# A change to a kernel

A Trainium2 kernel in raw Bass. Each change is traced through the code before it is run; then its result is given, and at the end why.

## The inputs

From the reference program:

~~~python
kernel_name = 'mk_perceiver_d2_seqx_r4_950e23'
~~~

The reference program's inputs, by name, type and shape:

~~~text
x: float32 [8, 64, 512]
ctx_512: float32 [8, 1601, 128]
L0_xattn_Wq: float32 [512, 512]
L0_xattn_Wkv_expand: float32 [1024, 128]
L0_xattn_Wout: float32 [512, 512]
L0_attn_w_qkv: float32 [512, 1536]
L0_attn_w_proj: float32 [512, 512]
L0_ffn_Wg: float32 [2, 512, 8]
L0_ffn_bg: float32 [2, 8]
L0_ffn_Wup: float32 [6, 512, 256]
L0_ffn_bup: float32 [6, 256]
L0_ffn_Wsw: float32 [6, 256, 256]
L0_ffn_bsw: float32 [6, 256]
L0_ffn_Wdn: float32 [6, 256, 512]
L0_ffn_bdn: float32 [6, 512]
L0_ffn_Wsu: float32 [512, 512]
L0_ffn_bsu: float32 [512]
L0_ffn_Wsa: float32 [256, 256]
L0_ffn_bsa: float32 [256]
L0_ffn_Wsd: float32 [512, 512]
L0_ffn_bsd: float32 [512]
L1_xattn_Wq: float32 [2048, 512]
L1_xattn_w_kc_q: float32 [16, 128, 384]
L1_xattn_w_kc_kv: float32 [16, 128, 128]
L1_xattn_W_qr: float32 [16, 384, 64]
L1_xattn_W_kr: float32 [16, 128, 64]
L1_xattn_Wo: float32 [512, 2048]
L1_attn_W_in: float32 [4384, 512]
L1_attn_conv_w: float32 [2304, 4]
L1_attn_conv_b: float32 [2304]
L1_attn_dt_bias: float32 [32]
L1_attn_A_log: float32 [32]
L1_attn_D_param: float32 [32]
L1_attn_norm_w: float32 [2048]
L1_attn_W_out: float32 [512, 2048]
L1_ffn_gate_w: float32 [512, 8]
L1_ffn_Wg: float32 [8, 512, 256]
L1_ffn_Wu: float32 [8, 512, 256]
L1_ffn_Wd: float32 [8, 256, 512]
L1_ffn_A: float32 [8, 512, 16]
L1_ffn_B: float32 [8, 16, 512]
~~~

## The kernel

This version passes the check below. Parts that the changes do not touch are left out, as marked.

~~~python
from contextlib import ExitStack
import numpy as np
import concourse.bass as bass
from concourse import mybir
F32 = mybir.dt.float32
F32R = mybir.dt.float32r
BF16 = mybir.dt.bfloat16
ALU = mybir.AluOpType
ACT = mybir.ActivationFunctionType
AX_X = mybir.AxisListType.X
P = 128
B, S, H = 8, 64, 512
T = B * S
FT = H // P
G = T // P
CTX, CD = 1601, 128
NH, HD = 16, 32
# ... lines 18 to 21 left out
XH, XQ, XR = 16, 384, 64
QT = XQ // P
KT = 13
LASTK = CTX - (KT - 1) * P
# ... lines 26 to 30 left out
MASKED = -1e30
CHUNK = 8 * P
def stream_plan():
    half = CHUNK // 2
    plan = [("A", (CHUNK,) + (half,) * FT + (CHUNK, CHUNK), 1),
# ... lines 36 to 42 stand in the diff
    return plan
def plan_starts():
    starts, n = {}, 0
    for stage, widths, reps in stream_plan():
        starts.setdefault(stage, n)
        n += len(widths) * reps
# ... lines 49 to 56 left out
CONSTANTS, CONSTANT_COLS = offsets([
    ("ident", P), ("mean", P), ("rope", P), ("causal", P), ("batch", P), ("upto", P), ("after", P),
    ("cos_b", S), ("sin_b", S), ("cos_q", QT * S), ("sin_q", QT * S),
    ("lower", NE * NE), ("select", NE * P), ("select_lora", P)])
SMALLS, SMALL_COLS = offsets([
# ... lines 62 to 64 left out
def shape_constants():
    c = np.zeros((P, CONSTANT_COLS), np.float32)
    def put(name, a):
        first, width = CONSTANTS[name]
# ... lines 69 to 92 left out
    put("cos_q", tiles(np.cos(fq)))
    put("sin_q", tiles(np.sin(fq) * sign_q))
# ... lines 95 to 102 left out
def lay_out(i):
    def tile(w, k, m):
        return w[k * P:(k + 1) * P, m * P:(m + 1) * P]
    def rows(a):
        return np.concatenate([a, np.zeros((P - a.shape[0], a.shape[1]), a.dtype)]) if a.shape[0] < P else a
    chunks = []
    def chunk(*tiles):
        chunks.append(np.concatenate(tiles, axis=1))
    wq, wkv, wo = i["L0_xattn_Wq"].T, i["L0_xattn_Wkv_expand"].T, i["L0_xattn_Wout"].T
# ... lines 112 to 125 left out
    def up_c(e):
        w, o = (i["L0_ffn_Wup"][e], 0) if e < GATED else (i["L0_ffn_Wsu"], 2 * (e - GATED))
        for m in range(2):
            chunk(*[tile(w, k, o + m) for k in range(FT)])
    def sw_c(e):
        w = i["L0_ffn_Wsw"][e] if e < GATED else i["L0_ffn_Wsa"]
        chunk(*[tile(w, k, m) for m in range(2) for k in range(2)])
    def down_c(e):
        w = i["L0_ffn_Wdn"][e] if e < GATED else i["L0_ffn_Wsd"][(e - GATED) * FF:(e - GATED + 1) * FF]
        for m in range(0, FT, 2):
            chunk(*[tile(w, k, n) for n in (m, m + 1) for k in range(2)])
    for _ in range(2):
# ... lines 138 to 140 left out
        for e in range(1, NE):
            sw_c(e)
            if e < NE - 1:
                up_c(e + 1)
            down_c(e - 1)
# ... lines 146 to 155 stand in the diff
    chunk(lat(0))
    for h in range(1, XH):
        chunk(lat(h), *out(h - 1))
    chunk(*out(XH - 1))
    w = i["L1_attn_W_in"].T
    four = lambda m: [tile(w, k, m) for k in range(FT)]
    chunk(*four(2 * IT), *four(2 * IT + 1))
    for m in range(0, IT, 2):
        chunk(*four(IT + m), *four(IT + m + 1))
        chunk(*four(m), *four(m + 1))
    wo = i["L1_attn_W_out"].T
    for k in range(0, IT, 2):
        chunk(*[tile(wo, n, m) for n in (k, k + 1) for m in range(FT)])
    lora_a = i["L1_ffn_A"].transpose(1, 0, 2).reshape(H, NE * LORA)
    lora_b = i["L1_ffn_B"].reshape(NE * LORA, H)
    chunk(*[tile(lora_a, k, 0) for k in range(FT)])
    wide = lambda w: chunk(*[tile(w, k, m) for m in range(2) for k in range(FT)])
    deep = lambda w: chunk(*[tile(w, k, m) for m in range(FT) for k in range(2)])
    wide(i["L1_ffn_Wg"][0])
# ... lines 175 to 181 left out
    widths = [w for _, body, reps in stream_plan() for _ in range(reps) for w in body]
# ... lines 183 to 185 left out
    def put(name, a):
        first, width = SMALLS[name]
# ... lines 188 to 213 left out
def perceiver_stack(nc, x_in, ctx_first, ctx_in, weights, small_in, constants_in, rope_k_in, x_out):
    starts = plan_starts()
    last_stage = LAST_STAGE
    with ExitStack() as held:
        def sb(name, shape, dt=F32, scope=None):
            return (scope or held).enter_context(nc.sbuf_tensor(name, shape, dt))
        def sem(name):
            return held.enter_context(nc.semaphore(name))
# ... lines 222 to 229 left out
        big = sb("big", [P, B * XH * S])
        psum = held.enter_context(nc.psum_tensor("psum", [P, 8, 512], F32))
        def bank(k):
            return psum[:, k, :]
        def by_batch(ap):
            return ap.rearrange("p (b s) -> p b s", s=S)
        def over_batches(ap):
            return ap.unsqueeze(1).broadcast_to([P, B, S])
        def constant(name, rows=P):
            first, width = CONSTANTS[name]
            return const[0:rows, first:first + width]
        def small_at(name, rows=P):
            first, width = SMALLS[name]
            return small[0:rows, first:first + width]
        ln_scope = ExitStack()
        xn = sb("xn", [P, 2, FT, T], F32R, ln_scope)
# ... lines 246 to 265 left out
        with ExitStack() as scope:
# ... lines 267 to 274 left out
            mid = sb("mid", [P, 2, T], F32, scope)
            mid_pairs = sb("mid_pairs", [P, 2, 2, 2, T], F32R, scope)
            mid_pair = mid_pairs[:, 0, :, :, :]
            lora_h = sb("lora_h", [P, T], F32, scope)
# ... lines 279 to 285 stand in the diff
        with ExitStack() as scope:
            conv_in = sb("conv_in", [P, 2, B, S + CONV_K - 1], F32, scope)
            conv_acc = sb("conv_acc", [P, 2, T], F32, scope)
            bc_t = sb("bc_t", [P, 2, T], F32, scope)
# ... lines 290 to 332 left out
        chunk_used = sem("chunk_used")
# ... lines 334 to 353 left out
        first, second = sem("first"), sem("second")
        hid_in, hid_high, hid_low = sem("hid_in"), sem("hid_high"), sem("hid_low")
        silu_done, mid_step = sem("silu_done"), sem("mid_step")
        mid_high, mid_low = sem("mid_high"), sem("mid_low")
        lora_done, lora_in = sem("lora_done"), sem("lora_in")
        mixed_out = sem("mixed_out")
# ... lines 360 to 368 stand in the diff
        kv_step = sem("kv_step")
        values_high, values_split = sem("values_high"), sem("values_split")
        keys_t, keys_high, keys_low = sem("keys_t"), sem("keys_high"), sem("keys_low")
        qu_high, qu_low = sem("qu_high"), sem("qu_low")
# ... lines 373 to 401 left out
        def run_region(eng, region, step):
            _, n0, at0, widths, reps = region
            ats = [at0 + P * sum(widths[:j]) for j in range(len(widths))]
            if reps == 1:
                for j, w in enumerate(widths):
                    step(n0 + j, (n0 + j) // 2, ats[j], (n0 + j) % 2, w)
                return
            first = 0
            if n0 == 0:
                for j, w in enumerate(widths):
                    step(j, 0, ats[j], j % 2, w)
                first = 1
            with eng.Fori(first, reps) as i:
                for j, w in enumerate(widths):
                    step(n0 + j + i * len(widths), (n0 + j) // 2 + i * (len(widths) // 2),
                         ats[j] + i * (sum(widths) * P), (n0 + j) % 2, w)
# ... lines 418 to 424 left out
        def quarter_part(q, part):
            at = (q % 2) * (CHUNK // 2)
            return wpair[:, 1 - q // 2, part, at:at + CHUNK // 2]
        def quarter_free(n):
            first = n - starts["C"]
            return starts["C"] - 1 + first // 2 if first < 4 else n - 3
        def loads_before(n):
            return 2 * 5 * NE // 2 if n >= starts["D1"] else 0
        REGIONS = [r for r in chunk_regions() if STAGES.index(r[0][0]) <= STAGES.index(last_stage)]
        def weight(slot, part, t, rows=P):
            return wpair[0:rows, slot, part, t * P:(t + 1) * P]
        @block.sync
        def _(sp):
# ... lines 438 to 441 left out
            def load(n, _, at, slot, width):
                if not unslotted(n):
                    sp.wait_ge(chunk_split, n - 1)
                sp.dma_start(landing[:, slot, 0:width],
# ... lines 446 to 452 stand in the diff
                if region[0] == "C":
                    for j in range(5 * NE):
                        n, at, half = region[1] + j, region[2] + P * (CHUNK // 2) * j, CHUNK // 2
                        sp.wait_ge(chunk_split, quarter_free(n))
                        sp.dma_start(quarter(landing, quarter_of(n)),
                                     weights[at:at + P * half].rearrange("(p n) -> p n", p=P)
# ... lines 459 to 465 stand in the diff
                        sp.dma_start(kv[:, :, :], ctx_in[bass.ds(b, 1)].rearrange("a p k d -> (a p) k d")
                                     ).then_inc(ctx_loaded, 16)
            sp.wait_ge(x_ready, 4 * (STAGES.index(last_stage) + 1))
            sp.dma_start(x_out, x[:, :, :]).then_inc(stored, 16)
            sp.wait_ge(stored, 16)
        @block.gpsimd
        def _(pool):
            def split(n, use, _, slot, width):
                pool.wait_ge(chunk_in[slot], 16 * (use - loads_before(region[1])) + 16)
# ... lines 475 to 477 left out
                pool.tensor_scalar(wpair[:, slot, 0, 0:width], landing[:, slot, 0:width], 1.0, 1.0,
                                   ALU.mult, ALU.mult).then_inc(chunk_high, 1)
# ... lines 480 to 483 left out
            def context_steps(b, buffer, reused):
                half = CD // 2
                cos, sin = rope_k[:, 0, :, :], rope_k[:, 1, :, :]
                pool.wait_ge(ctx_loaded, 16 * b + 16)
                pool.tensor_tensor(kv_turn[:, :, 0:half], kv[:, :, half:CD], sin[:, :, 0:half], ALU.mult)
                pool.tensor_tensor(kv_turn[:, :, half:CD], kv[:, :, 0:half], sin[:, :, half:CD],
                                   ALU.mult).then_inc(kv_step, 1)
                yield
                pool.wait_ge(kv_step, 3 * b + 1)
                pool.tensor_tensor(kv[:, :, :], kv[:, :, :], cos, ALU.mult).then_inc(kv_step, 1)
                yield
                pool.wait_ge(kv_step, 3 * b + 2)
                pool.tensor_tensor(kv[:, :, :], kv[:, :, :], kv_turn[:, :, :], ALU.add).then_inc(kv_step, 1)
                yield
                pool.wait_ge(kv_step, 3 * b + 3)
                if reused:
                    pool.wait_ge(context_sum, 4 * b - 4)
                pool.sem_inc(pool_started, 1)
                pool.tensor_scalar(kv_pair[:, buffer, 0, :, :], kv[:, :, :], 1.0, 1.0, ALU.mult, ALU.mult
                                   ).then_inc(values_high, 1)
                yield
                pool.wait_ge(values_high, b + 1)
                pool.tensor_tensor(kv_pair[:, buffer, 1, :, :], kv[:, :, :],
                                   kv_pair[:, buffer, 0, :, :].bitcast(F32), ALU.subtract
                                   ).then_inc(values_split, 1)
                yield
# ... lines 510 to 529 left out
            for region in REGIONS:
                if region[0] == "C":
                    for j in range(5 * NE):
                        split_quarter(region[1] + j)
                    continue
                if region[0] == "E" and region[1] == starts["E"] + 1:
                    _, n0, at0, widths, reps = region
                    def split_chunk(i, j):
                        split(n0 + 2 * i + j, (n0 + j) // 2 + i, at0, (n0 + j) % 2, widths[j])
# ... lines 539 to 541 left out
                    with pool.Fori(0, reps - 1) as i:
                        split_chunk(i, 1)
                        split(n0 + 2 + 2 * i, n0 // 2 + 1 + i, at0, n0 % 2, widths[0])
                        pool.wait_ge(decay_sum, 4 * i + 4)
                        decays_low(i + 1)
                    split_chunk(reps - 1, 1)
                    continue
# ... lines 549 to 561 stand in the diff
                        whole(context_steps(2 * i + j, j, True))
        CB, DB, EB, FB = starts["C"], starts["D1"], starts["E"], starts["F"]
        D3B = starts["D3"]
        BB = starts["B"]
        A_OUT, B_OUT, E_OUT = 1 + FT, BB + 2 + 2 * FT, EB + 1 + IT
# ... lines 567 to 581 left out
        def context_groups(k, last):
# ... lines 583 to 585 left out
            before = [("exps", q) for q in range(3)] + order
# ... lines 587 to 592 left out
        def _(pe):
            def product(out, w, act, start=False, stop=False):
                pe.matmul(out, w(0), act(0), start=start, stop=False)
                pe.matmul(out, w(0), act(1), start=False, stop=False)
                return pe.matmul(out, w(1), act(0), start=False, stop=stop)
            def tokens(pair, k):
                return lambda part: pair[:, part, k, :]
            def tile_of(slot, t):
                return lambda part: weight(slot, part, t)
            def chunk_ready(n):
                pe.wait_ge(chunk_split, n + 1)
# ... lines 604 to 622 left out
            def wide(slot, first_tile, act, out, kts=FT, close=True, norm=None):
                for k in range(kts):
                    if norm is not None:
                        pe.wait_ge(ln_low, 4 * norm + k + 1)
                    mm = product(out, tile_of(slot, first_tile + k), tokens(act, k),
                                 start=k == 0, stop=close and k == kts - 1)
                return mm
            TURNED = (1, 2)
            def attention_tile(u, h0, mask, rope, ahead):
# ... lines 632 to 635 left out
                for h in range(HPT):
                    rows = slice(h * HD, (h + 1) * HD)
# ... lines 638 to 677 left out
            def out_projection(n0, tiles):
                pe.wait_ge(heads_low, tiles)
                for c in range(2):
                    chunk_ready(n0 + c)
                    slot = (n0 + c) % 2
                    wide(slot, 0, heads_out, bank(2 * c)).then_inc(out_done, 1)
                    wide(slot, FT, heads_out, bank(2 * c + 1)).then_inc(chunk_used, 1)
# ... lines 685 to 694 left out
            def project(n, slot, k_bank, norm=None):
                chunk_ready(n)
                return wide(slot, 0, xn, bank(k_bank), norm=norm).then_inc(chunk_used, 1)
# ... lines 698 to 705 left out
            if runs("B"):
# ... lines 707 to 716 left out
                def queries_and_keys(f, first):
                    for side in range(2):
                        if first:
                            pe.wait_ge(v_in, G + side + 1)
# ... lines 721 to 758 left out
            def two_tiles(n, slot, act, first_bank, signal, kts=FT, norm=None):
                chunk_ready(n)
                wide(slot, 0, act, bank(first_bank), kts, norm=norm).then_inc(signal, 1)
                wide(slot, kts, act, bank(first_bank + 1), kts).then_inc(chunk_used, 1)
# ... lines 763 to 814 left out
            for p in range(2 if runs("C") else 0):
# ... lines 816 to 828 left out
                        second_products(p, e)
                    if e < NE - 1:
                        up_tiles(p, e + 1)
                    down_products(p, e - 1)
# ... lines 833 to 879 stand in the diff
                    for k in range(4 * part, min(4 * part + 4, KT)):
                        rows = P if k < KT - 1 else LASTK
                        at = (k - 4 * part) * P
                        mm = pe.transpose(bank(k_bank)[:, at:at + rows], kv[0:rows, k, :],
                                          constant("ident", rows)[:, 0:rows])
                    mm.then_inc(keys_t, 1)
                def score_row(i, k, r):
# ... lines 887 to 891 left out
                    for c in range(4):
                        pe.wait_ge(exp_done, 6 * unit + 3 * r + (1, 1, 2, 3)[c])
                        product(bank(c)[:, 0:402],
# ... lines 895 to 897 left out
                def turn_exp(i, k, q, k_bank):
                    if q == 0:
                        pe.wait_ge(exp_done, 6 * (8 * i + k) + 9)
                    for t in range(2 * q, min(2 * q + 2, KT)):
                        rows = P if t < KT - 1 else LASTK
# ... lines 903 to 907 left out
                def add_values(i, k, q):
# ... lines 909 to 917 left out
                    for t in range(2 * q, min(2 * q + 2, KT)):
                        rows = P if t < KT - 1 else LASTK
                        cols = slice((t % 2) * 256, (t % 2) * 256 + 256)
                        mm = product(bank(6)[:, 0:256],
                                     lambda part, t=t, rows=rows: kv_pair[0:rows, buffer, part, t, :],
                                     lambda part, rows=rows, cols=cols: expo_t[0:rows, q % 4, part, cols],
# ... lines 924 to 926 left out
                def units(i, last):
                    for k in range(8):
                        unit, batch = 8 * i + k, turned_batch(i, k, last)
                        groups = iter(context_groups(k, last))
                        def turn():
# ... lines 932 to 964 left out
                pe.wait_ge(q_lat_in, XH + 1)
# ... lines 966 to 991 left out
                pe.wait_ge(context_done, 4 * B + 1)
# ... lines 993 to 1002 left out
            if runs("E"):
                layer_norm(4)
                chunk_ready(EB)
                wide(EB % 2, 0, xn, bank(0), norm=4).then_inc(bc_done, 1)
                wide(EB % 2, FT, xn, bank(1)).then_inc(chunk_used, 1)
# ... lines 1008 to 1084 left out
            if runs("F"):
                layer_norm(5)
                chunk_ready(FB)
                wide(FB % 2, 0, xn, bank(7), norm=5).then_inc(chunk_used, 1)
# ... lines 1089 to 1114 left out
        def _(act):
            def layer_norm(k):
# ... lines 1117 to 1124 left out
                for f in range(FT):
                    act.wait_ge(ln_normal, 4 * k + f + 1)
                    act.copy(xn[:, 0, f, :], xc[:, f, :]).then_inc(ln_high, 1)
# ... lines 1128 to 1130 left out
            def values_in(stage):
                for g in range(G):
                    act.wait_ge(v_done, G * stage + g + 1) if stage == 0 or g < G - 1 else act.wait_ge(chunk_used, BB + 2)
                    act.copy(v_tok[:, g, :], bank(g)).then_inc(v_in, 1)
            def attention_tile(u, f, ahead):
# ... lines 1136 to 1141 left out
                def turned_in(h):
                    act.wait_ge(prob_turned, HPT * u + h + 1)
                    act.copy(prob_t[:, h % 2, :, :].rearrange("p g k -> p (g k)"), bank(1 + h % 2)).then_inc(prob_in, 1)
# ... lines 1145 to 1166 left out
            def spread_copies(first_spread, count, first_bank, targets):
                for e in range(count):
                    act.wait_ge(spread, first_spread + e + 1)
                    act.copy(targets(e), bank(first_bank(e))).then_inc(spread_in, 1)
            def gate_exps(p, steps):
                act.wait_ge(logits, p + 1)
                act.copy(w_rows[:, :], bank(4)[0:NE, :]).then_inc(logits_in, 1)
                act.wait_ge(gate_step, GATE_0[p] + steps)
# ... lines 1175 to 1190 left out
            def middle_high(p, e):
                expert = NE * p + e
                if expert >= 2:
                    before = c_chunks(*divmod(expert - 2, NE))[2]
                    act.wait_ge(chunk_used, before + 2)
                for m in range(2):
                    act.wait_ge(mid_step, 4 * expert + m + 3)
                    act.copy(mid_pairs[:, e % 2, 0, m, :], mid[:, m, :]).then_inc(mid_high, 1)
            if runs("C"):
                layer_norm(2)
                for p in range(2):
# ... lines 1202 to 1211 left out
                        middle_high(p, e)
                    for m in range(FT if p == 0 else 0):
                        act.wait_ge(second_in, m + 1)
                        act.copy(xn[:, 0, m, :], sq[:, m, :]).then_inc(second_high, 1)
            if runs("D"):
# ... lines 1217 to 1241 stand in the diff
                    at, width = 512 * part, min(512, CTX - 512 * part)
                    act.copy(kv_t[:, buffer, 0, at:at + width], bank(k_bank)[:, 0:width]).then_inc(keys_high, 1)
                    if part == 3:
                        act.copy(kv_t[:, buffer, 0, CTX:CTX + 1], bank(k_bank)[:, width - 1:width]
                                 ).then_inc(keys_high, 1)
                def unit_queries(i, k):
                    act.copy(q_pair[:, k % 2, 0, :], big[:, bass.ds(256 * (8 * i + k), 256)]).then_inc(qu_high, 1)
# ... lines 1249 to 1259 left out
                def exp_t_in(i, k, q, k_bank):
                    act.wait_ge(exp_t, 7 * (8 * i + k) + q + 1)
                    rows, width = (P, 512) if q < 6 else (LASTK, 256)
                    act.copy(expo_t[0:rows, q % 4, 0, 0:width], bank(k_bank)[0:rows, 0:width]
                             ).then_inc(exp_t_high, 1)
                def units(i, last):
                    for k in range(8):
                        batch = turned_batch(i, k, last)
                        groups = iter(context_groups(k, last))
                        def turned_in(count):
                            for _ in range(count):
                                kind, q, k_bank, _ = next(groups)
# ... lines 1272 to 1293 left out
                        act.copy(out_c[:, :], bank(6)[:, 0:256]).then_inc(context_in, 1)
# ... lines 1295 to 1298 left out
                act.wait_ge(q_lat_in, XH + 1)
# ... lines 1300 to 1314 left out
                def latents_in(h, buffer):
# ... lines 1316 to 1319 left out
                    act.copy(lat_pair[:, buffer, 0, :], bank(buffer)).then_inc(lat_high, 1)
                act.wait_ge(context_done, 4 * B + 1)
# ... lines 1322 to 1333 left out
            if runs("E"):
# ... lines 1335 to 1337 left out
                def conv_input(m, earlier):
                    if earlier is not None:
                        act.wait_ge(conv_step, earlier)
                    act.copy(conv_in[:, m, :, CONV_K - 1:], by_batch(bank(m))).then_inc(xs_copied, 1)
# ... lines 1342 to 1414 left out
        def _(dve):
            def low(out, value, high):
                return dve.tensor_tensor(out, value, high.bitcast(F32), ALU.subtract)
# ... lines 1418 to 1532 left out
            def gate_c(p):
                first_b, _ = SMALLS["c_gate_bias"]
# ... lines 1535 to 1563 left out
            def hidden_low(p, e):
                expert = NE * p + e
                for m in range(2):
                    dve.wait_ge(hid_high, 2 * expert + m + 1)
                    low(hid_pair[:, 1, m, :], hid[:, m, :], hid_pair[:, 0, m, :]).then_inc(hid_low, 1)
            def products_c(p, e):
# ... lines 1570 to 1572 left out
                for m in range(2):
                    dve.wait_ge(silu_done, 2 * expert + m + 1)
                    dve.tensor_tensor(mid[:, m, :], act_o[:, m, :], hid[:, m, :], ALU.mult).then_inc(mid_step, 1)
            def weighted_c(p, e):
                expert = NE * p + e
                for m in range(2):
                    dve.wait_ge(mid_step, 4 * expert + m + 1)
                    dve.tensor_tensor(mid[:, m, :], mid[:, m, :], wide_w[:, e, :], ALU.mult).then_inc(mid_step, 1)
# ... lines 1581 to 1586 left out
            def middle(expert, e, other, down_before=None):
# ... lines 1588 to 1590 left out
                for m in range(2):
                    dve.wait_ge(silu_done, 2 * expert + m + 1)
                    dve.tensor_tensor(mid[:, m, :], act_o[:, m, :], other(m), ALU.mult).then_inc(mid_step, 1)
                for m in range(2):
                    dve.wait_ge(mid_step, 4 * expert + m + 1)
                    dve.tensor_tensor(mid[:, m, :], mid[:, m, :], wide_e, ALU.mult).then_inc(mid_step, 1)
# ... lines 1597 to 1601 left out
                for m in range(2):
                    dve.wait_ge(mid_high, 2 * expert + m + 1)
                    low(mid_pair[:, 1, m, :], mid[:, m, :], mid_pair[:, 0, m, :]).then_inc(mid_low, 1)
# ... lines 1605 to 1609 left out
            if runs("C"):
# ... lines 1611 to 1613 left out
                for p in range(2):
# ... lines 1615 to 1622 left out
                    for e in range(1, NE):
# ... lines 1624 to 1628 left out
                        if p and e == 2:
                            for m in range(FT):
                                dve.tensor_tensor(x[:, m, :], x[:, m, :], xc[:, m, :], ALU.add).then_inc(x_kept, 1)
                    last_chunk = CB + C_CHUNKS * (p + 1) - 1
                    for m in range(FT):
                        sum_ready(p, m, last_chunk)
                        if p == 0:
                            dve.tensor_tensor(sq[:, m, :], xc[:, m, :], bank(4 + m), ALU.add).then_inc(second_in, 1)
                            if m:
                                dve.wait_ge(second_high, m)
                                low(xn[:, 1, m - 1, :], sq[:, m - 1, :], xn[:, 0, m - 1, :]).then_inc(second_low, 1)
                        else:
                            dve.wait_ge(x_kept, m + 1)
                            add_tile(m, 4 + m)
                    if p == 0:
                        dve.wait_ge(second_high, FT)
                        low(xn[:, 1, FT - 1, :], sq[:, FT - 1, :], xn[:, 0, FT - 1, :]).then_inc(second_low, 1)
            if runs("D"):
# ... lines 1647 to 1676 stand in the diff
                    ins = low(kv_t[:, buffer, 1, at:at + width], bank(k_bank)[:, 0:width],
                              kv_t[:, buffer, 0, at:at + width])
                    if part == 3:
                        ins = low(kv_t[:, buffer, 1, CTX:CTX + 1], bank(k_bank)[:, width - 1:width],
                                  kv_t[:, buffer, 0, CTX:CTX + 1])
                    ins.then_inc(keys_low, 1)
                def unit_queries(i, k):
                    unit = 8 * i + k
                    dve.wait_ge(qu_high, unit + 1)
                    low(q_pair[:, k % 2, 1, :], big[:, bass.ds(256 * unit, 256)], q_pair[:, k % 2, 0, :]
                        ).then_inc(qu_low, 1)
                def half_max(i, k, r, half):
                    row = 2 * (8 * i + k) + r
                    dve.wait_ge(scored, 4 * row + 2 * half + 2)
                    dve.tensor_reduce(part_max[:, r, half:half + 1], psum[:, 2 * half:2 * half + 2, 0:402],
# ... lines 1692 to 1697 left out
                def row_scales(i, k):
                    unit = 8 * i + k
                    dve.wait_ge(exp_done, 6 * unit + 9)
                    dve.tensor_reduce(sums[:, 0, :], part_sum[:, k % 2, :, :], AX_X, ALU.add).then_inc(summed, 1)
# ... lines 1702 to 1704 left out
                    for r in range(2):
                        dve.tensor_scalar(diag[:, k % 2, r, :], constant("ident"), sums[:, 1, r:r + 1], float(H),
                                          ALU.mult, ALU.mult).then_inc(diagonal, 1)
                def exp_t_in(i, k, q, k_bank):
                    dve.wait_ge(exp_t_high, 7 * (8 * i + k) + q + 1)
                    rows, width = (P, 512) if q < 6 else (LASTK, 256)
                    low(expo_t[0:rows, q % 4, 1, 0:width], bank(k_bank)[0:rows, 0:width],
                        expo_t[0:rows, q % 4, 0, 0:width]).then_inc(exp_t_low, 1)
                def units(i, last):
                    for k in range(8):
                        unit, batch = 8 * i + k, turned_batch(i, k, last)
                        groups = iter(context_groups(k, last))
                        def turned_in(count):
                            for _ in range(count):
                                kind, q, k_bank, _ = next(groups)
# ... lines 1720 to 1740 left out
                        dve.tensor_tensor(big[:, bass.ds(256 * unit, 256)], out_c[:, :], bank(6)[:, 256:512],
                                          ALU.mult).then_inc(context_done, 1)
# ... lines 1743 to 1765 left out
                def latents_in(h, buffer):
                    dve.wait_ge(lat_high, h + 1)
                    low(lat_pair[:, buffer, 1, :], bank(buffer), lat_pair[:, buffer, 0, :]).then_inc(lat_low, 1)
# ... lines 1769 to 1776 left out
                for m in range(FT):
                    dve.wait_ge(d_out, m + 1) if m < FT - 1 else dve.wait_ge(chunk_used, D3B + XH + 1)
                    add_tile(m, 4 + m)
            if runs("E"):
# ... lines 1781 to 1785 left out
                def convolve(v, tile):
                    accs = [by_batch(conv_acc[:, m, :]) for m in range(2)]
                    for m in range(2):
# ... lines 1789 to 1791 left out
                        dve.tensor_scalar(accs[m], conv_in[:, m, :, 0:S], conv_w[:, bass.ds(CONV_K * (tile + m), 1)],
                                          conv_b[:, bass.ds(tile + m, 1)], ALU.mult, ALU.add).then_inc(conv_step, 1)
                    for t in range(1, CONV_K):
                        for m in range(2):
                            dve.wait_ge(conv_step, 8 * v + 2 * t + m - 1)
                            dve.scalar_tensor_tensor(out=accs[m], in0=conv_in[:, m, :, t:t + S],
                                                     scalar=conv_w[:, bass.ds(CONV_K * (tile + m) + t, 1)],
                                                     in1=accs[m], op0=ALU.mult, op1=ALU.add).then_inc(conv_step, 1)
# ... lines 1800 to 1803 left out
                dve.tensor_tensor(dt, heads(bank(2)[:, 0:G * MH]), small_at("dt_bias").unsqueeze(1).broadcast_to([P, G, MH]),
                                  ALU.add).then_inc(dt_step, 1)
                dve.wait_ge(dt_step, 1)
                dve.tensor_scalar(dt_s[:, 1, :], dt_s[:, 0, :], 0.0, None, ALU.max).then_inc(dt_step, 1)
                dve.scalar_tensor_tensor(out=dt_s[:, 2, :], in0=dt_s[:, 0, :], scalar=-1.0, in1=dt_s[:, 0, :],
                                         op0=ALU.mult, op1=ALU.min).then_inc(dt_step, 1)
# ... lines 1810 to 1812 left out
                dve.tensor_tensor(dt_s[:, 0, :], dt_s[:, 1, :], dt_s[:, 4, :], ALU.add).then_inc(dt_step, 1)
# ... lines 1814 to 1819 left out
                dve.tensor_copy(after_r[:, :], constant("after"))
# ... lines 1821 to 1929 left out
~~~

## The check

Each version is built for the chip and then run in the instruction-level simulator with its race detector on. The run must end, and the outputs must be finite and agree with the reference within bounds. A version can fail by a data race, a semaphore race, a deadlock, NaN or inf, wrong values, a read of memory that it has not written, or a refusal by the build. The simulator fills memory that was never written with NaN and refuses most reads of bytes that still belong to an earlier tile. The race detector takes semaphore waits and drains, with what follows from them, as order. Queue order serves between TensorE's matmuls and transposes, except in the row-tile case below; on another engine it does not order a compute instruction's write after an earlier compute instruction's read, whatever the distance. It also counts as data races, when nothing orders them, two engines on one PSUM bank and 32-partition quadrant, reads included; two matmuls from different row tiles of one tiling mode into one bank and quadrant; and two Pool instructions in which different Q7 cores both read or both write the same 16 partitions, the cores being counted from each operand's start partition. A wait on an engine's compute instruction covers its earlier compute instructions. Most reads of SBUF or PSUM bytes last written under another tensor's name are refused, padding included.

## Change 1, to the kernel above

~~~diff
--- before.py
+++ after.py
@@ -36,7 +36,7 @@
             ("B", (CHUNK, CHUNK), 1), ("B", (half, half), FT), ("B", (CHUNK, CHUNK), 1)]
     for _ in range(2):
         plan += [("C", (half,) * 10, NE // 2)]
-    plan += [("D1", (CHUNK, 6 * P), XH),
+    plan += [("D1", (half, CHUNK), 1), ("D1", (6 * P, CHUNK), XH - 2), ("D1", (6 * P, half, 6 * P), 1),
              ("D3", (P,), 1), ("D3", (5 * P, 5 * P), 7), ("D3", (5 * P, 4 * P), 1),
              ("E", (CHUNK,), 1), ("E", (CHUNK, CHUNK), IT // 2), ("E", (CHUNK, CHUNK), 4),
              ("F", (half, CHUNK, CHUNK, half), 1), ("F", (CHUNK,) * 6, 3), ("F", (CHUNK,) * 4, 1)]
@@ -146,10 +146,17 @@
         down_c(NE - 1)
     wq = i["L1_xattn_Wq"].T
     turn = (np.arange(XQ) + XQ // 2) % XQ
+    states = lambda h: [tile(wq, k, h) for k in range(FT)]
+    absorbs = lambda h: [rows(i["L1_xattn_W_kr"][h].T), rows(i["L1_xattn_W_qr"][h].T)]
+    chunk(*states(0))
+    chunk(*states(1), *absorbs(0))
     for h in range(XH):
         kc = i["L1_xattn_w_kc_q"][h]
-        chunk(*[tile(wq, k, h) for k in range(FT)], kc, rows(i["L1_xattn_W_kr"][h].T))
-        chunk(kc[:, turn], rows(i["L1_xattn_W_qr"][h].T))
+        chunk(kc, kc[:, turn])
+        if h < XH - 2:
+            chunk(*states(h + 2), *absorbs(h + 1))
+        elif h < XH - 1:
+            chunk(*absorbs(h + 1))
     wo = i["L1_xattn_Wo"].T
     lat = lambda h: i["L1_xattn_w_kc_kv"][h].T
     out = lambda h: [tile(wo, h, m) for m in range(FT)]
@@ -279,7 +286,7 @@
             lora_w = sb("lora_w", [P, T], F32, scope)
             lora_pair = sb("lora_pair", [P, 2, T], F32R, scope)
         with ExitStack() as scope:
-            hk_pair = sb("hk_pair", [P, 2, T], F32R, scope)
+            hk_pair = sb("hk_pair", [P, 2, 2, T], F32R, scope)
             by_cos, by_sin = sq, xc
             turned_pair = sb("turned_pair", [P, 2, 2, QT, T], F32R, scope)
             absorb_pair = sb("absorb_pair", [P, 2, 2, QT * P], F32R, scope)
@@ -360,9 +367,9 @@
         second_in, second_high, second_low = sem("second_in"), sem("second_high"), sem("second_low")
         x_kept = sem("x_kept")
         hk_done, hk_high, hk_low = sem("hk_done"), sem("hk_high"), sem("hk_low")
-        absorbed, absorb_high, absorb_low = sem("absorbed"), sem("absorb_high"), sem("absorb_low")
+        absorb_high, absorb_low = sem("absorb_high"), sem("absorb_low")
         q_big, q_turned = sem("q_big"), sem("q_turned")
-        turn_step = sem("turn_step")
+        q_by_cos, q_by_sin, q_rotated = sem("q_by_cos"), sem("q_by_sin"), sem("q_rotated")
         rope_high, rope_low = sem("rope_high"), sem("rope_low")
         q_lat, q_lat_in = sem("q_lat"), sem("q_lat_in")
         tables_in, ctx_loaded = sem("tables_in"), sem("ctx_loaded")
@@ -446,7 +453,7 @@
                              weights[bass.ds(at, P * width)].rearrange("(p n) -> p n", p=P)
                              ).then_inc(chunk_in[slot], 16)
             for region in REGIONS:
-                if region[0] == "D1":
+                if region[1] == starts["D1"]:
                     sp.wait_ge(x_ready, 4 * 3)
                     sp.dma_start(rope_k[:, :, :, :], rope_k_in.rearrange("a p k d -> p a k d")).then_inc(tables_in, 16)
                     sp.dma_start(kv[:, :, :], ctx_in[0]).then_inc(ctx_loaded, 16)
@@ -459,7 +466,7 @@
                                      ).then_inc(quarter_in[quarter_of(n)], 16)
                     continue
                 run_region(sp, region, load)
-                if region[0] == "D1":
+                if region[1] + 3 == starts["D3"]:
                     with sp.Fori(1, B) as b:
                         sp.wait_ge(keys_t, 4 * b)
                         sp.wait_ge(values_split, b)
@@ -549,13 +556,19 @@
                 if region[0] != "D1":
                     run_region(pool, region, split)
                     continue
-                _, n0, at0, widths, _ = region
-                pool.wait_ge(tables_in, 16)
-                steps = context_steps(0, 0, False)
-                for part in range(5):
-                    run_region(pool, ("D1", n0 + 6 * part, at0 + 3 * part * sum(widths) * P, widths, 3), split)
-                    next(steps)
-                run_region(pool, ("D1", n0 + 30, at0 + 15 * sum(widths) * P, widths, 1), split)
+                _, n0, at0, widths, reps = region
+                if n0 == starts["D1"]:
+                    pool.wait_ge(tables_in, 16)
+                if reps == 1:
+                    run_region(pool, region, split)
+                else:
+                    steps = context_steps(0, 0, False)
+                    for part in range(5):
+                        run_region(pool, ("D1", n0 + 6 * part, at0 + 3 * part * sum(widths) * P, widths,
+                                          3 if part < 4 else 2), split)
+                        next(steps)
+                if n0 + 3 != starts["D3"]:
+                    continue
                 whole(context_steps(1, 1, False))
                 with pool.Fori(1, B // 2) as i:
                     for j in range(2):
@@ -833,47 +846,58 @@
                 down_products(p, NE - 1)
             if runs("D"):
                 layer_norm(3)
-                def absorbed_queries(h, buffer):
-                    pe.wait_ge(rope_low, QT * h + QT)
-                    for k in range(QT):
-                        mm = product(bank(7), lambda part, k=k: absorb_pair[:, buffer, part, k * P:(k + 1) * P],
-                                     lambda part, k=k: turned_pair[:, buffer, part, k, :],
-                                     start=k == 0, stop=k == QT - 1)
-                    mm.then_inc(q_lat, 1)
-                def query_head(h, slot, buffer, before):
-                    n = DB + 2 * h
+                def head_states(h):
+                    n = DB + max(2 * h - 1, 0)
                     chunk_ready(n)
-                    if before:
+                    if h:
                         pe.wait_ge(hk_low, h)
-                    wide(slot, 0, xn, bank(0), norm=None if before else 3).then_inc(hk_done, 1)
-                    chunk_ready(n + 1)
-                    if before:
+                    wide(n % 2, 0, xn, bank(0), norm=None if h else 3).then_inc(hk_done if h else chunk_used, 1)
+                def head_absorb(h):
+                    n = DB + 2 * h + 1
+                    first = FT if h < XH - 1 else 0
+                    chunk_ready(n)
+                    if h == 1:
+                        pe.wait_ge(absorb_low, 1)
+                    elif h:
                         pe.wait_ge(q_lat_in, h)
                     for k in range(QT):
                         mm = product(bank(7)[:, k * P:(k + 1) * P],
-                                     lambda part, k=k: weight(1 - slot, part, QT + k, XR),
-                                     lambda part: weight(slot, part, FT + QT, XR), start=True, stop=True)
-                    mm.then_inc(absorbed, 1)
+                                     lambda part, k=k: weight(n % 2, part, first + 1 + k, XR),
+                                     lambda part: weight(n % 2, part, first, XR), start=True, stop=True)
+                    mm.then_inc(chunk_used, 1)
+                def head_queries(h):
+                    n = DB + 2 + 2 * h
+                    chunk_ready(n)
                     pe.wait_ge(hk_low, h + 1)
-                    for side in range(2):
-                        if before:
-                            pe.wait_ge(turn_step, 3 * QT * h - (2 * QT, 1)[side])
-                        for k in range(QT):
-                            mm = product(bank(1 + QT * side + k),
-                                         tile_of(slot, FT + k) if side == 0 else tile_of(1 - slot, k),
-                                         lambda part: hk_pair[:, part, :], start=True, stop=True)
-                            mm.then_inc(chunk_used if k == QT - 1 else (q_big, q_turned)[side], 1)
+                    for k in range(QT):
+                        for side in range(2):
+                            if h:
+                                pe.wait_ge((rope_low, q_by_sin)[side], QT * (h - 1) + k + 1)
+                            mm = product(bank(1 + QT * side + k), tile_of(n % 2, QT * side + k),
+                                         lambda part: hk_pair[:, h % 2, part, :], start=True, stop=True)
+                            mm.then_inc(q_big if side == 0 else chunk_used if k == QT - 1 else q_turned, 1)
+                def absorbed_queries(h):
+                    pe.wait_ge(rope_low, QT * h + QT)
                     pe.wait_ge(absorb_low, h + 1)
-                    if before:
-                        absorbed_queries(h - 1, 1 - buffer)
-                slot = DB % 2
-                query_head(0, slot, 0, False)
-                with pe.Fori(0, (XH - 2) // 2) as i:
-                    for j in (1, 2):
-                        query_head(2 * i + j, slot, j % 2, True)
-                query_head(XH - 1, slot, 1, True)
-                pe.wait_ge(q_lat_in, XH)
-                absorbed_queries(XH - 1, 1)
+                    if h == XH - 1:
+                        pe.wait_ge(q_lat_in, XH)
+                    for k in range(QT):
+                        mm = product(bank(7), lambda part, k=k: absorb_pair[:, h % 2, part, k * P:(k + 1) * P],
+                                     lambda part, k=k: turned_pair[:, h % 2, part, k, :],
+                                     start=k == 0, stop=k == QT - 1)
+                    mm.then_inc(q_lat, 1)
+                head_states(0)
+                head_states(1)
+                head_absorb(0)
+                for h in range(XH):
+                    head_queries(h)
+                    if h:
+                        absorbed_queries(h - 1)
+                    if h < XH - 2:
+                        head_states(h + 2)
+                    if h < XH - 1:
+                        head_absorb(h + 1)
+                absorbed_queries(XH - 1)
                 def turn_keys(b, part, k_bank):
                     if part == 0:
                         pe.wait_ge(kv_step, 3 * b + 3)
@@ -1217,25 +1241,29 @@
                 layer_norm(3)
                 def latent_queries_in(h):
                     act.wait_ge(q_lat, h + 1)
-                    act.copy(big[:, :].rearrange("p (b c) -> p b c", b=B)[:, :, bass.ds(h * S, S)],
+                    act.copy(big[:, :].rearrange("p (b c) -> p b c", b=B)[:, :, h * S:(h + 1) * S],
                              by_batch(bank(7))).then_inc(q_lat_in, 1)
-                def query_head(h, buffer, before):
-                    act.wait_ge(hk_done, h + 1)
-                    act.copy(hk_pair[:, 0, :], bank(0)).then_inc(hk_high, 1)
-                    act.wait_ge(absorbed, h + 1)
-                    act.copy(absorb_pair[:, buffer, 0, :], bank(7)[:, 0:QT * P]).then_inc(absorb_high, 1)
-                    for k in range(QT):
-                        if k == QT - 1 and before:
-                            latent_queries_in(h - 1)
-                        act.wait_ge(turn_step, 3 * QT * h + QT + 2 * k + 2)
-                        act.copy(turned_pair[:, buffer, 0, k, :], by_cos[:, k, :]).then_inc(rope_high, 1)
+                def states_high(h):
+                    act.wait_ge(hk_done, h) if h else act.wait_ge(chunk_used, DB + 1)
+                    act.copy(hk_pair[:, h % 2, 0, :], bank(0)).then_inc(hk_high, 1)
+                def absorb_highs(h):
+                    act.wait_ge(chunk_used, DB + 2 * h + 2)
+                    act.copy(absorb_pair[:, h % 2, 0, :], bank(7)[:, 0:QT * P]).then_inc(absorb_high, 1)
                 act.preload_act_table_set("exp_and_others")
                 act.sem_inc(q_lat_in, 1)
-                query_head(0, 0, False)
-                with act.Fori(0, (XH - 2) // 2) as i:
-                    for j in (1, 2):
-                        query_head(2 * i + j, j % 2, True)
-                query_head(XH - 1, 1, True)
+                states_high(0)
+                states_high(1)
+                absorb_highs(0)
+                for h in range(XH):
+                    for k in range(QT):
+                        if k == 1 and h:
+                            latent_queries_in(h - 1)
+                        act.wait_ge(q_rotated, QT * h + k + 1)
+                        act.copy(turned_pair[:, h % 2, 0, k, :], bank(1 + k)).then_inc(rope_high, 1)
+                    if h < XH - 2:
+                        states_high(h + 2)
+                    if h < XH - 1:
+                        absorb_highs(h + 1)
                 latent_queries_in(XH - 1)
                 def keys_in(b, buffer, part, k_bank):
                     act.wait_ge(keys_t, 4 * b + part + 1)
@@ -1647,30 +1675,49 @@
                 layer_norm(3)
                 cos_q = constant("cos_q").rearrange("p (k s) -> p k s", k=QT)
                 sin_q = constant("sin_q").rearrange("p (k s) -> p k s", k=QT)
-                def query_head(h, buffer):
+                def states_low(h):
                     dve.wait_ge(hk_high, h + 1)
-                    low(hk_pair[:, 1, :], bank(0), hk_pair[:, 0, :]).then_inc(hk_low, 1)
+                    low(hk_pair[:, h % 2, 1, :], bank(0), hk_pair[:, h % 2, 0, :]).then_inc(hk_low, 1)
+                def absorb_lows(h):
                     dve.wait_ge(absorb_high, h + 1)
-                    low(absorb_pair[:, buffer, 1, :], bank(7)[:, 0:QT * P], absorb_pair[:, buffer, 0, :]
+                    low(absorb_pair[:, h % 2, 1, :], bank(7)[:, 0:QT * P], absorb_pair[:, h % 2, 0, :]
                         ).then_inc(absorb_low, 1)
-                    for k in range(QT):
-                        dve.wait_ge(q_big, 2 * h + k + 1) if k < 2 else dve.wait_ge(chunk_used, DB + 2 * h + 1)
-                        dve.tensor_tensor(by_batch(by_cos[:, k, :]), by_batch(bank(1 + k)),
-                                          over_batches(cos_q[:, k, :]), ALU.mult).then_inc(turn_step, 1)
-                    for k in range(QT):
-                        dve.wait_ge(q_turned, 2 * h + k + 1) if k < 2 else dve.wait_ge(chunk_used, DB + 2 * h + 2)
-                        dve.tensor_tensor(by_batch(by_sin[:, k % 2, :]), by_batch(bank(1 + QT + k)),
-                                          over_batches(sin_q[:, k, :]), ALU.mult).then_inc(turn_step, 1)
-                        dve.wait_ge(turn_step, 3 * QT * h + QT + 2 * k + 1)
-                        dve.tensor_tensor(by_cos[:, k, :], by_cos[:, k, :], by_sin[:, k % 2, :], ALU.add
-                                          ).then_inc(turn_step, 1)
-                    for k in range(QT):
-                        dve.wait_ge(rope_high, QT * h + k + 1)
-                        low(turned_pair[:, buffer, 1, k, :], by_cos[:, k, :], turned_pair[:, buffer, 0, k, :]
-                            ).then_inc(rope_low, 1)
-                with dve.Fori(0, XH // 2) as i:
-                    for j in range(2):
-                        query_head(2 * i + j, j)
+                def by_cos(h, k):
+                    dve.wait_ge(q_big, QT * h + k + 1)
+                    dve.tensor_tensor(by_batch(bank(1 + k)), by_batch(bank(1 + k)),
+                                      over_batches(cos_q[:, k, :]), ALU.mult).then_inc(q_by_cos, 1)
+                def times_sin(h, k):
+                    dve.wait_ge(q_turned, 2 * h + k + 1) if k < 2 else dve.wait_ge(chunk_used, DB + 2 * h + 3)
+                    if h:
+                        dve.wait_ge(q_rotated, QT * (h - 1) + k + 1)
+                    dve.tensor_tensor(by_batch(by_sin[:, k, :]), by_batch(bank(1 + QT + k)),
+                                      over_batches(sin_q[:, k, :]), ALU.mult).then_inc(q_by_sin, 1)
+                def rotated(h, k):
+                    dve.wait_ge(q_by_cos, QT * h + k + 1)
+                    dve.wait_ge(q_by_sin, QT * h + k + 1)
+                    dve.tensor_tensor(bank(1 + k), bank(1 + k), by_sin[:, k, :], ALU.add).then_inc(q_rotated, 1)
+                def rotated_low(h, k):
+                    dve.wait_ge(rope_high, QT * h + k + 1)
+                    low(turned_pair[:, h % 2, 1, k, :], bank(1 + k), turned_pair[:, h % 2, 0, k, :]
+                        ).then_inc(rope_low, 1)
+                states_low(0)
+                states_low(1)
+                for h in range(XH):
+                    by_cos(h, 0)
+                    times_sin(h, 0)
+                    absorb_lows(h)
+                    by_cos(h, 1)
+                    times_sin(h, 1)
+                    rotated(h, 0)
+                    by_cos(h, 2)
+                    times_sin(h, 2)
+                    rotated(h, 1)
+                    rotated_low(h, 0)
+                    rotated(h, 2)
+                    rotated_low(h, 1)
+                    rotated_low(h, 2)
+                    if h < XH - 2:
+                        states_low(h + 2)
                 def keys_in(b, buffer, part, k_bank):
                     dve.wait_ge(keys_high, 5 * b + part + (1 if part < 3 else 2))
                     at, width = 512 * part, min(512, CTX - 512 * part)
~~~

### Trace

1. Hunks in order.
 - `stream_plan`: D1 becomes (half, CHUNK) once, (6P, CHUNK) 14 times, (6P, half, 6P) once.
 - `lay_out`: new chunk order for states, absorbs and the kc pair.
 - `hk_pair`: gains a leading pair, [P,2,2,T].
 - Semaphores: `absorbed` and `turn_step` go; `q_by_cos`, `q_by_sin`, `q_rotated` come.
 - Sync: table loads at the first D1 region, the context loop after the last.
 - Pool: context steps spread over the 14-rep region.
 - PE: `head_states` (bank 0), `head_absorb` (bank 7), `head_queries` (banks 1–6), `absorbed_queries` (bank 7), all unrolled.
 - ACT: `states_high`, `absorb_highs`, the turned copy now out of bank 1+k.
 - DVE: rotation in place in banks 1–3, `by_sin` indexed by k.

2. Do plan and layout agree? `absorbs(h)` is one tile of W_kr plus three of W_qr, 4P. The sequence is states(0) = 4P, then states(1)+absorbs(0) = 8P. For h = 0..13 it is 6P then 8P; h = 14 gives 6P then 4P; h = 15 gives 6P. That is 2 + 28 + 3 = 33 chunks, matching the plan width by width.

3. Do PE chunk numbers match? states(h) is in DB+2h-1 (DB for h=0), absorb(h) in DB+2h+1, queries(h) in DB+2+2h. For h=0: DB, DB+1, DB+2. For h=7: 13, 15, 16. For h=15: states DB+29, absorb DB+31 with `first` = 0, queries DB+32. All agree with the layout. `chunk_used` rises once per chunk: by states(0), by every absorb, and by every query's last product, 1+16+16 = 33.

4. The odd count of 33 flips the slot parity of D3 and E. The printed E code uses `EB % 2`, and `run_region` takes slot and use from n. The D3 code on PE is left out, so nothing is concluded there.

5. Pool and sync. The fourteen repetitions split as 3+3+3+3+2, and five `next(steps)` reach all five yields. `n0 + 3 != starts["D3"]` lets only the last region go on to `context_steps(1, 1, False)`; sync's `region[1] + 3 == starts["D3"]` picks the same one. Both close.

6. `hk_pair` and bank 0. `states_high(h)` waits `hk_done` h, or `chunk_used` DB+1 for h=0; `head_states(h)` waits `hk_low` h before overwriting bank 0. `states_high(2)` rewrites `hk_pair[0]` after `hk_done` 2, which PE issues behind `head_queries(0)`; the Trainium skill says matmuls complete in program order, so the old reads are finished. Space grows by 2·512·4 = 4096 bytes in one scope; the total cannot be formed from the printed lines.

7. Banks 1–6. For k=0, h=1, PE waits `rope_low` 1 before bank 1 and `q_by_sin` 1 before bank 4. ACT reads bank 1 after `q_rotated` 1, DVE's low part after `rope_high` 1, so the engines hand the bank over one after another. `by_sin[k]` is rewritten after `q_rotated` 3(h-1)+k+1. Each DVE result in PSUM is float32, with one PSUM input in `rotated`, and `rotated_low` takes one PSUM and one SBUF input; operands are legal. The name `by_cos` becomes a local function on DVE, and the printed DVE uses are all calls.

8. `turned_pair` and `absorb_pair`. Writing `turned_pair[h%2]` for h follows products of `head_queries(h)`, issued after `absorbed_queries(h-2)`. `absorb_pair[h%2]` for h is written after `head_absorb(h)`, which also stands after `absorbed_queries(h-2)`. Neither pair is overwritten early.

9. Bank 7 has two users. PE's issue order is: absorb(0); h=0: queries(0), states(2), absorb(1); h=1: queries(1), absorbed_queries(0), states(3), absorb(2); h=2: queries(2), absorbed_queries(1), states(4), absorb(3). So absorb(1)'s result is in bank 7 when `absorbed_queries(0)` begins its write with `start=k == 0` over all 512 columns. Is absorb(1) already read out by then?
 Its readers are ACT's `absorb_highs(1)` (after `chunk_used` DB+4) and DVE's `absorb_lows(1)` (after `absorb_high` 2). The latter raises `absorb_low` to 2.
 The write's waits are `pe.wait_ge(rope_low, QT * h + QT)` = 3 and `pe.wait_ge(absorb_low, h + 1)` = 1 for h=0. Value 1 comes from `absorb_lows(0)`, the earlier head.

10. Can another wait supply the order? `head_queries(1)` just before waits `chunk_ready(DB+4)`, `hk_low` 2, `rope_low` up to 3 and `q_by_sin` up to 3.
 - DVE: `rope_low` 3 is `rotated_low(0, 2)`, the last low part of trip 0. Then follow `states_low(2)`, `by_cos(1, 0)`, `times_sin(1, 0)` and only then `absorb_lows(1)`. `q_by_sin` 3 is earlier still, in trip 0.
 - ACT: `rope_low` 3 implies `rope_high` 3, after which come `states_high(2)` and `absorb_highs(1)`. So ACT's read is also not implied.
 - `chunk_split` for DB+4 depends on slot reuse, hence on `chunk_used` for DB+2; that is PE's own progress and not a read of bank 7.
 The removed code had `pe.wait_ge(absorb_low, h + 1)` in `query_head(h)` before `absorbed_queries(h - 1)`, one count more than the new wait at that place.

11. Middle trip h=7: bank 7 holds absorb(7), and `absorbed_queries(6)` waits `absorb_low` 7, satisfied by `absorb_lows(6)`; `absorb_lows(7)` gives 8. At h=15, `absorbed_queries(14)` waits 15 against a needed 16. Only the final `absorbed_queries(15)` is covered, by 16 and `q_lat_in` 16. The gap repeats for fifteen heads.

12. Other direction on bank 7: `head_absorb(2)` waits `q_lat_in` 2, made of the initial `act.sem_inc` and `latent_queries_in(0)`, so latent results are drained before the overwrite. absorb(1) waits `absorb_low` 1. No cycle appears: ACT's `latent_queries_in(h-1)` at k=1 needs `q_lat` h, whose inputs come from trip h-1, so progress is possible.

13. Weighing. The build sees legal operands, and no wait is unmeetable. The gap of steps 9–11 leaves a PE write to bank 7 unordered against ACT and DVE reads of the same bank and quadrants. Timing makes it close too: after `rope_low` 3 PE has only six k=2 matmuls left, while DVE has three instructions ahead of its read. A value error could follow for `absorb_pair`, but the unordered access is met first and on every schedule. The forecast is a data race on PSUM bank 7, at `absorbed_queries(0)`.

Verdict before the run: it fails with a data race (chance of passing: 4 in 100).

### Result

The version failed with a data race.

~~~text
PsumBankConflict: PSUM bank conflict (core 0): PE WRITE(psum) and the earlier Activation READ(psum) both use PSUM bank 7, partitions 0-31, and nothing orders them: the earlier instruction is Activation instruction #380 and engine PE is only synchronized with Activation instructions through #378.
Prior Instruction I-8954 : ACT TensorCopy wait:S[chunk_used]>=103 out=[dt.float32r@absorb_pair_set+768:[[1536, 128], [1, 384]]] in=[dt.float32@psum_set+3584:[[4096, 128], [1, 384]]]  update:S[absorb_high]++1
Current Instruction I-3953 :  PE Matmult wait:S[absorb_low]>=1 out=[dt.float32@psum_set+3584:[[4096, 128], [1, 512]]] in=[dt.float32r@turned_pair_set:[[6144, 128], [1, 512]], dt.float32r@absorb_pair_set:[[1536, 128], [1, 128]]] start_tensor_calc=True stop_tensor_calc=False tile_size=(128, 128) tile_position=(0, 0) 
~~~

## Trying a fix

Step 9 found it. The prior instruction is `absorb_highs(1)`, with `chunk_used` >= 103 and half 1 of `absorb_pair`; the current one is the first product of `absorbed_queries(0)`, waiting `absorb_low` >= 1. A repair must wait for the next head's low part too, stopping at `XH`.

~~~diff
--- before.py
+++ after.py
@@ -879,5 +879,5 @@
                 def absorbed_queries(h):
                     pe.wait_ge(rope_low, QT * h + QT)
-                    pe.wait_ge(absorb_low, h + 1)
+                    pe.wait_ge(absorb_low, min(h + 2, XH))
                     if h == XH - 1:
                         pe.wait_ge(q_lat_in, XH)
~~~

Count h + 2 comes from `absorb_lows(h + 1)`, which follows ACT's copy, so both reads of bank 7 precede the write; the last head keeps 16. DVE reaches that low part after `by_cos(h + 1, 0)` and `times_sin(h + 1, 0)`, fed by `head_queries(h + 1)`, which PE issues earlier, so no cycle arises. The other printed bank handovers close. The risk left is the parity flip of D3, whose PE code is left out. Chance of passing: 84 in 100.

The patched version passed the check.

The check passes, so the wait on the later low part closes the gap for all fifteen heads; D3 and the space total raise no fault there either. The patched version was not run on a chip. It is a cure and, of the change, undoes only the lowered count of the `absorb_low` wait. It gives up no lawful overlap: for every head but the last, `absorbed_queries(h)` now starts only after `absorb_lows(h + 1)` is done, and the shared bank 7 requires that order in this issue order.

## Why change 1 failed

The PSUM page of the Trainium skill states the rule: two engines on one bank and quadrant at once raise an error and return wrong data, without arbitration. Before the change, `pe.wait_ge(absorb_low, h + 1)` in `query_head(h)` stood directly before `absorbed_queries(h - 1)`. A run on a chip could thus end with that error and wrong data whenever they overlap, or read overwritten data; no such run is shown.

The trace in hindsight. The forecast was right. Step 9 decided it, and step 10 checked that no other wait supplies the order: `rope_low` 3 reaches ACT only through its third turned copy. Steps 2, 3 and 11 hold on a recount: 33 chunks, 1+16+16 rises of `chunk_used`, and fifteen uncovered heads.

Step 10's remark on `chunk_split` rests partly on left-out split lines. Step 4 left the D3 parity open, and step 6 the SBUF total; the patched version, which differs only in the `absorb_low` wait, settles both as far as the check goes.

To carry over. When a reordering issues the next head's product into a shared PSUM bank before the current head's second use of it, check that use's waits against the latest occupant's readers, as well as against the head whose operands it consumes.
